# A change to a kernel

A Trainium2 kernel in raw Bass. Each change is traced through the code before it is run; then its result is given, and at the end why.

## The inputs

From the reference program:

~~~python
kernel_name = 'mk_adaln_d1_jaxref_r4_f8030c'
_drawn_inputs = setup_inputs
def setup_inputs(seed: int=0):
    np.random.seed(seed)
    _w = jnp.asarray
    def _L0_attn_setup():
        import jax, jax.numpy as jnp
        import numpy as np
        BATCH, SEQ, D_MODEL, D_STATE = (4, 1024, 512, 256)
        key = jax.random.key(seed)
        kx, kb, kc = jax.random.split(key, 3)
        x = jax.random.normal(kx, (BATCH, SEQ, D_MODEL), dtype=jnp.float32)
        B = jax.random.normal(kb, (D_STATE, D_MODEL), dtype=jnp.float32) * 0.01
        C = jax.random.normal(kc, (D_MODEL, D_STATE), dtype=jnp.float32) * 0.01
        D = jnp.zeros((D_MODEL,), dtype=jnp.float32)
        return {'x': x, 'B': B, 'C': C, 'D': D}
    _L0_attn_in = _L0_attn_setup()
    def _L0_ffn_setup():
        import jax, jax.numpy as jnp
        import numpy as np
        E = 8
        K = 2
        DIM = 512
        INTER = 352
        N_SHARED = 2
        STD = 0.02
        key = jax.random.key(seed)
        ks = jax.random.split(key, 9)
        B, S = (2, 512)
        return {'x': jax.random.normal(ks[0], (B, S, DIM), dtype=jnp.float32), 'gate_w': jax.random.normal(ks[1], (E, DIM), dtype=jnp.float32) * STD, 'router_bias': jnp.zeros((E,), dtype=jnp.float32), 'W1': jax.random.normal(ks[2], (E, DIM, INTER), dtype=jnp.float32) * STD, 'W3': jax.random.normal(ks[3], (E, DIM, INTER), dtype=jnp.float32) * STD, 'W2': jax.random.normal(ks[4], (E, INTER, DIM), dtype=jnp.float32) * STD, 'sw1': jax.random.normal(ks[5], (N_SHARED * INTER, DIM), dtype=jnp.float32) * STD, 'sw3': jax.random.normal(ks[6], (N_SHARED * INTER, DIM), dtype=jnp.float32) * STD, 'sw2': jax.random.normal(ks[7], (DIM, N_SHARED * INTER), dtype=jnp.float32) * STD}
    _L0_ffn_in = _L0_ffn_setup()
    _L0_c = _w((lambda *s: np.random.randn(*s).astype(np.float32) * 0.05)(1, 512))
    _L0_wmod = _w((lambda *s: np.random.randn(*s).astype(np.float32) * 0.05)(512, 6 * 512) * 512 ** (-0.5))
    _d = {'L0_attn_x': _L0_attn_in['x'], 'L0_attn_B': _L0_attn_in['B'], 'L0_attn_C': _L0_attn_in['C'], 'L0_attn_D': _L0_attn_in['D'], 'L0_ffn_gate_w': _L0_ffn_in['gate_w'], 'L0_ffn_router_bias': _L0_ffn_in['router_bias'], 'L0_ffn_W1': _L0_ffn_in['W1'], 'L0_ffn_W3': _L0_ffn_in['W3'], 'L0_ffn_W2': _L0_ffn_in['W2'], 'L0_ffn_sw1': _L0_ffn_in['sw1'], 'L0_ffn_sw3': _L0_ffn_in['sw3'], 'L0_ffn_sw2': _L0_ffn_in['sw2'], 'L0_c': _L0_c, 'L0_wmod': _L0_wmod}
    _x0 = _d['L0_attn_x']
    _d['L0_attn_x'] = jax.random.normal(jax.random.fold_in(jax.random.key(seed), 1), (1, 2048, 512), dtype=_x0.dtype)
    del _x0
    return _d
def setup_inputs(seed=0):
    import zlib
    import numpy as np
    out = dict(_drawn_inputs(seed))
    spreads = {'L0_attn_D': (0.0, 0.325), 'L0_ffn_router_bias': (0.0, 0.8)}
    factors = {'L0_attn_B': 6.532,
     'L0_attn_C': 6.521,
     'L0_ffn_gate_w': 8.0,
     'L0_ffn_W1': 7.96,
     'L0_ffn_W3': 7.806,
     'L0_ffn_W2': 7.794,
     'L0_ffn_sw1': 3.999,
     'L0_ffn_sw3': 3.911,
     'L0_ffn_sw2': 3.904}
    for name, (base, spread) in spreads.items():
        noise = np.random.default_rng([zlib.crc32(name.encode()), seed]).standard_normal(out[name].shape)
        drawn = base * np.exp(spread * noise) if base else spread * noise
        out[name] = jnp.asarray(drawn.astype(out[name].dtype))
    for name, factor in factors.items():
        out[name] = (out[name] * factor).astype(out[name].dtype)
    return out
~~~

## The kernel

This version passes the check below. Parts that the changes do not touch are left out, as marked.

~~~python
from contextlib import ExitStack
import concourse.bass as bass
from concourse import mybir
F32 = mybir.dt.float32
F32R = mybir.dt.float32r
BF16 = mybir.dt.bfloat16
I32 = mybir.dt.int32
U32 = mybir.dt.uint32
ALU = mybir.AluOpType
ACT = mybir.ActivationFunctionType
AX = mybir.AxisListType
P = 128
T, D, N, F, E = 2048, 512, 256, 352, 8
KD, KN = D // P, N // P
NT = T // P
NP = NT // 2
KF = -(-F // P)
FP = KF * P
UP = 2 * F
WSZ = KD * UP + KF * D
WDN = KD * UP
PIECES = [(0, WDN // 2), (WDN // 2, WDN), (WDN, WSZ)]
NW = len(PIECES)
SMAX = 2 * T // P + E
SMIN = 2 * T // P
# ... lines 26 to 31 stand in the diff
_sizes = [("ident", P), ("tri", P), ("ones", P), ("io", 2 * E), ("io8", 2 * E), ("eoff", E),
          ("steps", SMAX), ("thr", NT), ("even", SMAX // 2), ("jseq", E + 2), ("jseq0", E + 2),
# ... lines 34 to 41 left out
TB_ORDER = TB_NEED + SMAX + 1
# ... lines 43 to 46 left out
TB_PAR = TB_ITERS + 2
TBW = TB_PAR + E + 4
def build(nc, x, ccol, wmod, bt, ct, dvec, gwt, rb, w_all, consts, out):
    hs = nc.dram_tensor("hs_rows", (T, D), F32, kind="Internal").ap()
    xs = nc.dram_tensor("xs_rows", (E * R + P, D), F32, kind="Internal").ap()
    ys = nc.dram_tensor("ys_rows", (SMAX * P, D), F32, kind="Internal").ap()
    with ExitStack() as ctx:
        def sb(name, shape, dt=F32):
            return ctx.enter_context(nc.sbuf_tensor(name, shape, dt))
        def sem(name):
            return ctx.enter_context(nc.semaphore(name))
        bank = [ctx.enter_context(nc.psum_tensor(f"bank{i}", [P, 512], F32)) for i in range(8)]
        cst = sb("cst", [P, CW])
        def const(name):
            return cst[:, COL[name][0]:COL[name][1]]
        ident = const("ident")
# ... lines 63 to 70 stand in the diff
        bhi = sb("bhi", [P, KD, N], F32R)
        blo = sb("blo", [P, KD, N], F32R)
        chi = sb("chi", [P, KN, D], F32R)
        clo = sb("clo", [P, KN, D], F32R)
        gw = sb("gw", [P, KD, E])
        rbias = sb("rbias", [P, E])
        cols = sb("cols", [P, 2, KD])
        bsa = sb("bsa", [P, KN])
        c_in = sb("c_in", [P, KD])
        sil = sb("sil", [P, KD])
# ... lines 81 to 91 left out
        xtf = sb("xtf", [P, 2, D])
# ... lines 93 to 96 left out
        ve1 = sb("ve1", [P, 2])
        ve2 = sb("ve2", [P, 2])
# ... lines 99 to 104 stand in the diff
        rc = sb("rc", [P, 2, E])
        rm = sb("rm", [P, 2])
# ... lines 107 to 109 left out
        idx4 = [sb(f"idx4{b}", [P, 4], U32) for b in range(2)]
        sw = sb("sw", [P, 2, NT])
        den = sb("den", [P, NT])
        wts = sb("wts", [P, NT, 2])
        pos = sb("pos", [P, NT, 2])
# ... lines 115 to 127 left out
        xah, xal = sb("xah", [P, 2, D], F32R), sb("xal", [P, 2, D], F32R)
        xbh = thi[:, :, :].rearrange("p a b -> p (a b)").rearrange("p (b d) -> p b d", b=2)
        xbl = tlo[:, :, :].rearrange("p a b -> p (a b)").rearrange("p (b d) -> p b d", b=2)
        s1 = sb("s1", [P, F])
# ... lines 132 to 137 stand in the diff
        fbuf = mods[:, 2, :]
        btr = xtf[:, :, :].rearrange("p b d -> p (b d)").rearrange("p (k n) -> p k n", k=KD)
# ... lines 140 to 142 left out
        ring = [x_all[:, NT // 2 + r * KD:NT // 2 + (r + 1) * KD, :] for r in range(2)] + [
            raw[:, r * KD * D:(r + 1) * KD * D].rearrange("p (k n) -> p k n", k=KD) for r in range(2)]
        l_small = sem("l_small")
        l_gate = sem("l_gate")
# ... lines 147 to 149 left out
        l_w0 = [sem(f"l_w0{k}") for k in range(NW)]
        s_w0 = sem("s_w0")
# ... lines 152 to 158 left out
        s_ga, s_gb = sem("s_ga"), sem("s_gb")
# ... lines 160 to 171 left out
        s_tlo = sem("s_tlo")
# ... lines 173 to 176 left out
        s_xa, s_xb, s_xd = sem("s_xa"), sem("s_xb"), sem("s_xd")
        s_at = sem("s_at")
        s_x1 = sem("s_x1")
        s_u = sem("s_u")
        s_h2 = sem("s_h2")
        s_nat = sem("s_nat")
# ... lines 183 to 188 stand in the diff
        s_fa = sem("s_fa")
        s_scat = sem("s_scat")
# ... lines 191 to 193 left out
        w_hi, w_raw, w_ready = [sem(f"w_hi{k}") for k in range(NW)], sem("w_raw"), sem("w_ready")
        q = {}
        for sec in "ASC":
            for n in ("xt", "xhi", "xlo", "up", "silu", "g", "gt", "ghi", "glo", "dn", "y", "idx"):
                q[sec, n] = sem(f"{n}_{sec}")
            q[sec, "xin"] = [sem(f"xin{j}_{sec}") for j in range(2)]
            q[sec, "ydma"] = [sem(f"ydma{j}_{sec}") for j in range(2)]
# ... lines 201 to 204 left out
        def iterations(eng, body, first=0):
            for it in range(first, 5):
                body(it, it, it)
            with eng.Fori(5, NP) as it:
                body(it, 5, NP - 1)
            for it in range(NP, NP + 4):
                body(it, it, it)
        at = [0]
        def value(eng, v):
            if isinstance(v, int):
                return v
            at[0] += 1
# ... lines 217 to 228 stand in the diff
                n = eng.value_load(ti[0:1, TB_N + e:TB_N + e + 1], min_val=0, max_val=T)
                eng.dma_start(xs[bass.ds(n + e * R, P), :], zrow[:, :]).then_inc(done, 16)
# ... lines 231 to 246 left out
        def _(sp):
# ... lines 248 to 262 left out
            sp.dma_start(dbc, dvec.to_broadcast([P, D])).then_inc(l_attn, 16)
# ... lines 264 to 267 left out
            for k, (a, b) in enumerate(PIECES):
                sp.dma_start(raw[:, a:b], w_all[SHARED_A * P:(SHARED_A + 1) * P, a:b]).then_inc(l_w0[k], 16)
            tiles(1)
            sp.dma_start(gw[:, :, :], gwt).then_inc(l_gate, 16)
            sp.dma_start(rbias[:, :], rb.to_broadcast([P, E])).then_inc(l_gate, 16)
            sp.wait_ge(pchain, 3)
            sp.dma_start(ys[SMIN * P:, :].rearrange("(s p) d -> p s d", p=P),
                         zrow[:, :].unsqueeze(1).to_broadcast([P, SMAX - SMIN, D])).then_inc(s_pad, 16)
            sp.dma_start(xs[E * R:, :], zrow[:, :]).then_inc(s_pad, 16)
            sp.wait_ge(s_mod, 6)
# ... lines 278 to 293 stand in the diff
                    sp.dma_start(hs[bass.ds(p * 2 * P, 2 * P), :].rearrange("(b p) d -> p b d", p=P),
                                 h2[:, :, :]).then_inc(s_nat, 16)
# ... lines 296 to 298 left out
            def load(src, j, row):
                sp.dma_start(xin[:, j, :], src[bass.ds(row, P), :]).then_inc(q["S", "xin"][j], 16)
# ... lines 301 to 303 left out
            sp.wait_ge(s_scat, 64 * NP)
# ... lines 305 to 312 left out
            def next_b(i, j):
                row = row_of(i * 2 + (j + 3))
# ... lines 315 to 353 left out
            for j in range(2):
                sp.wait_ge(q["C", "ydma"][j], 16 * NP)
        @block.gpsimd
        def _(pool):
# ... lines 358 to 361 left out
            def fetch(row, off, slot_free):
# ... lines 363 to 369 stand in the diff
                for k in pieces:
                    a, b = PIECES[k]
                    pool.wait_ge(pchain, 3)
# ... lines 373 to 380 stand in the diff
                    pool.wait_ge(s_t, p * 2 + 2)
                    if lo > 1:
                        pool.wait_ge(s_xd, p)
# ... lines 384 to 390 left out
                    pool.tensor_tensor(xp, xp, tmpa[:, :, :], ALU.add).then_inc(s_xd, 1)
            def body(it, lo, hi):
# ... lines 393 to 410 left out
                    with_d(it, lo, hi)
# ... lines 412 to 441 stand in the diff
            pool.wait_ge(s_ga, 1)
# ... lines 443 to 461 left out
            with pool.Fori(3, jend) as n:
                row = table(n + (TB_ORDER - 1), 0, E)
                fin = table(n + (TB_FIN - 2), 1, SMAX)
                off = table(n + (TB_PAR), 0, WSZ)
# ... lines 466 to 473 left out
            def gather(i, j, first):
                known, used = value(pool, i * 4 + (2 * j + 2)), None if first else value(pool, i * 2 + (j - 1))
# ... lines 476 to 485 left out
            with pool.Fori(1, NP) as i:
# ... lines 487 to 489 left out
        def _(act):
            def hidden(p, j, lo):
                n = p * 2 + (j + 1)
# ... lines 493 to 499 stand in the diff
                act.activation(gth[:, :], bank[4 + j][:, 0:FP], ACT.Copy).then_inc(q["A", "ghi"], 1)
# ... lines 501 to 507 stand in the diff
                    act.wait_ge(s_tT, p + 1)
                    if lo > 1:
                        act.wait_ge(s_stp, p)
                    for j in range(2):
                        act.activation(thi[:, :, j * P:j * P + P],
                                       bank[2 + j][:, :].rearrange("p (k m) -> p k m", k=KD),
                                       ACT.Copy).then_inc(s_thi, 1)
# ... lines 515 to 517 left out
                if live(3, lo, hi):
                    p = it - 3
# ... lines 520 to 535 stand in the diff
                    act.wait_ge(s_stp, p + 1)
# ... lines 537 to 547 left out
                    act.activation(shi[:, :, :], st[:, :, :], ACT.Copy).then_inc(s_shi, 1)
                if is_last(lo):
# ... lines 550 to 555 stand in the diff
                m = WM[i]
# ... lines 557 to 561 left out
                modulation(i)
# ... lines 563 to 568 stand in the diff
            def high(i, j):
                act.wait_ge(q["S", "xt"], i * 2 + (j + 1))
                act.activation(xbh[:, j, :], bank[j][:, :], ACT.Copy).then_inc(q["S", "xhi"], 1)
            def result(i, j, first):
# ... lines 573 to 575 left out
                act.activation(ybuf[:, j, :], bank[5 + j][:, :], ACT.Copy).then_inc(q["S", "y"], 1)
            def step(i, j, c, end):
                first = isinstance(i, int) and end
                if first or not end:
                    if not first:
                        act.wait_ge(q["S", "up"], i * 2 + j)
# ... lines 582 to 598 left out
        def _(pe):
            def product(dst, pairs):
                n = len(pairs)
                for m, (ah, al, bh, bl) in enumerate(pairs):
                    pe.matmul(dst, ah, bh, start=(m == 0), stop=False)
                    pe.matmul(dst, ah, bl, start=False, stop=False)
                    mm = pe.matmul(dst, al, bh, start=False, stop=(m == n - 1))
                return mm
            def modulation(i):
# ... lines 608 to 610 left out
                for k in range(KD):
                    mm = pe.matmul(bank[i % 2][:, :], silb[k], ring[i % 4][:, k, :],
# ... lines 613 to 618 left out
            for j in range(2):
                for k in range(KD):
                    mm = pe.transpose(bank[4 + j][:, k * P:(k + 1) * P], mods[:, j, k * P:(k + 1) * P], ident)
# ... lines 622 to 625 left out
            for n in range(KN):
                for k in range(KD):
                    mm = pe.matmul(bank[6][:, n:n + 1], btr[:, k, n * P:(n + 1) * P],
                                   cols[:, 0, k:k + 1], start=(k == 0), stop=(k == KD - 1))
            mm.then_inc(s_bsaT, 1)
            def transposes(dst, src):
                for k in range(KD):
                    mm = pe.transpose(dst[:, k * P:(k + 1) * P], src[:, k * P:(k + 1) * P], ident)
                return mm
            def up(sec, i, j, off, there=None):
                xh, xl = (xah, xal) if sec == "A" else (xbh, xbl)
                pe.wait_ge(q[sec, "xlo"], i * 2 + (j + 1))
                for m in range(KD):
                    a = slice(m * P, (m + 1) * P)
# ... lines 640 to 648 stand in the diff
                mm.then_inc(q[sec, "up"], 1)
            def down(sec, i, j, off, to, there=None):
                pe.wait_ge(q[sec, "glo"], i * 2 + (j + 1))
                if there:
# ... lines 653 to 659 stand in the diff
                    pe.matmul(dst, gth[:, a], wl, start=False, stop=False)
                    mm = pe.matmul(dst, gtl[:, a], wh, start=False, stop=(m == KF - 1))
                mm.then_inc(q[sec, "dn"], 1)
            def turn_g(dst):
                for m in range(KF):
                    mm = pe.transpose(dst[:, m * P:(m + 1) * P], gbuf[:, m * P:(m + 1) * P], ident)
                return mm
            def body(it, lo, hi):
                if live(1, lo, hi):
                    p = it - 1
                    pe.wait_ge(s_t, p * 2 + 2)
                    if lo > 1:
                        pe.wait_ge(s_tlo, p * 2)
                    if lo > 3:
                        pe.wait_ge(q["A", "g"], (it - 4) * 2 + 2)
                    for j in range(2):
                        mm = transposes(bank[2 + j], tbuf[:, j, :])
                    mm.then_inc(s_tT, 1)
                if live(3, lo, hi):
                    p = it - 3
                    pe.wait_ge(s_h2, p * 2 + 2)
                    if lo > 3:
                        pe.wait_ge(q["A", "glo"], p * 2)
                    for j in range(2):
                        mm = transposes(bank[4 + j], h2[:, j, :])
                    mm.then_inc(s_h2T, 1)
                if live(2, lo, hi):
                    p = it - 2
                    pe.wait_ge(s_slo, p + 1)
                    if lo > 2:
                        pe.wait_ge(s_x1, p * 2)
                    if lo == 3:
                        pe.wait_ge(s_modc, 6)
                    if lo > 3:
                        pe.wait_ge(q["A", "y"], (it - 4) * 2 + 1)
                    for j in range(2):
                        t = slice(j * P, (j + 1) * P)
                        mm = product(bank[j][:, :], [(shi[:, n, t], slo[:, n, t], chi[:, n, :], clo[:, n, :])
                                                     for n in range(KN)])
                    mm.then_inc(s_at, 1)
                def last_tile():
# ... lines 701 to 733 stand in the diff
                    pe.matmul(bank[7][:, all_:all_ + E], ones_b[:, :], mask[:, 0, :], start=True, stop=False)
# ... lines 735 to 743 stand in the diff
                    p = it - 1
                    pe.wait_ge(s_thi, p * 2 + 2)
                    pe.wait_ge(s_tlo, p * 2 + 2)
                    if lo > 1:
                        pe.wait_ge(s_tanh, p * 2)
                    for n in range(KN):
                        t = slice(n * P, (n + 1) * P)
                        mm = product(bank[6][:, n * 2 * P:(n + 1) * 2 * P],
# ... lines 752 to 760 stand in the diff
                        pe.wait_ge(q["A", "y"], (it - 4) * 2 + 1)
# ... lines 762 to 767 stand in the diff
            pe.wait_ge(s_foldc, 1)
            pe.wait_ge(s_modc, 5)
            pe.wait_ge(l_gate, 32)
            body(2, 2, 2)
            pe.wait_ge(s_x1, 2)
# ... lines 773 to 786 left out
            def step(i, j, c, end):
                first, last = isinstance(i, int) and end, not isinstance(i, int) and end
                off = pe.snap(off_b[j], min_val=0, max_val=WSZ)
# ... lines 790 to 796 left out
                if not first:
                    off = pe.snap(off_b[1 - j], min_val=0, max_val=WSZ)
# ... lines 799 to 823 left out
        def _(dve):
# ... lines 825 to 843 left out
            def product_a(p, j, lo):
                n = p * 2 + (j + 1)
                dve.wait_ge(q["A", "silu"], n)
                if lo > 3 or j:
                    dve.wait_ge(q["A", "gt"], p * 2 + j)
                dve.tensor_tensor(gbuf[:, 0:F], s1[:, :], bank[3][:, 0:F], ALU.mult).then_inc(q["A", "g"], 1)
            def low_a(p, j, lo):
                dve.wait_ge(q["A", "ghi"], p * 2 + (j + 1))
                dve.tensor_tensor(gtl[:, :], bank[4 + j][:, 0:FP], gth[:, :].bitcast(F32),
                                  ALU.subtract).then_inc(q["A", "glo"], 1)
            def finish_a(p, j, lo):
                dve.wait_ge(q["A", "dn"], p * 2 + (j + 1))
# ... lines 856 to 865 stand in the diff
                for n in which:
                    if n == 0:
                        dve.wait_ge(s_sc, p + 1)
                        ins = dve.tensor_tensor(sel[:, :, :], sc[:, pair, :],
                                                rbias[:, :].unsqueeze(1).to_broadcast([P, 2, E]), ALU.add)
                    else:
                        dve.wait_ge(s_rt, p * KR + n)
                    if n in (1, 7):
                        ins = dve.tensor_reduce(rm[:, :], sel[:, :, :], AX.X, ALU.max)
                    if n in (2, 8):
                        ins = dve.tensor_tensor(ra[:, :, :], sel[:, :, :], of_both(rm), ALU.is_equal)
                    if n in (3, 9):
                        ins = dve.scalar_tensor_tensor(rc[:, :, :], ra[:, :, :], -float(E), io8, ALU.mult, ALU.add)
                    if n in (4, 10):
                        ins = dve.tensor_reduce(ri[:, :], rc[:, :, :], AX.X, ALU.min)
                    if n in (5, 11):
                        ins = dve.tensor_tensor(oh[n // 11][:, pair, :], io, of_both(ri), ALU.is_equal)
                    if n == 6:
                        ins = dve.scalar_tensor_tensor(sel[:, :, :], oh[0][:, pair, :], -BIG, sel[:, :, :],
                                                       ALU.mult, ALU.add)
                    if n == 12:
                        ins = dve.tensor_tensor(mask[:, :, :], oh[0][:, pair, :], oh[1][:, pair, :], ALU.add)
                    if n == 13:
                        dve.wait_ge(s_rank, p + 1)
                        ins = dve.tensor_tensor(rc[:, :, :], bank[7][:, 2 * E:4 * E].rearrange("p (t e) -> p t e", e=E),
                                                rbase[:, :].unsqueeze(1).to_broadcast([P, 2, E]), ALU.add)
                    if n == 14:
                        ins = dve.tensor_tensor(rbase[:, :], bank[7][:, 4 * E:5 * E], rbase[:, :], ALU.add)
                    if n in (15, 17):
                        ins = dve.tensor_tensor(ra[:, :, :], rc[:, :, :], oh[(n - 15) // 2][:, pair, :], ALU.mult)
# ... lines 896 to 904 stand in the diff
            S, J = SMAX, E + 2
# ... lines 906 to 941 left out
            def table_rest():
# ... lines 943 to 952 left out
                link(dve.tensor_scalar(ti[:, TB_OFF:TB_OFF + S + 1], tqi[:, :], float(WSZ), None, ALU.mult), False)
# ... lines 954 to 958 left out
                dve.tensor_copy(ti[:, TB_ORDER:TB_ORDER + J], tr[:, 1:1 + J])
# ... lines 960 to 973 stand in the diff
                    if lo > 1:
                        dve.wait_ge(s_stp, p)
                    for j in range(2):
                        t = slice(j * P, (j + 1) * P)
                        dve.tensor_tensor(tlo[:, :, t], bank[2 + j][:, :].rearrange("p (k m) -> p k m", k=KD),
                                          thi[:, :, t].bitcast(F32), ALU.subtract).then_inc(s_tlo, 1)
# ... lines 980 to 986 stand in the diff
                    p = it - 2
                    dve.wait_ge(s_at, p + 1)
                    dve.wait_ge(s_xd, p + 1)
                    for j in range(2):
                        xt = x_all[:, bass.ds(p * 2 + j, 1), :].rearrange("p a d -> p (a d)")
                        dve.tensor_tensor(xt, bank[j][:, :], xt, ALU.add).then_inc(s_x1, 1)
# ... lines 993 to 998 left out
                if live(2, lo, hi):
# ... lines 1000 to 1002 left out
                    dve.wait_ge(s_x1, done)
# ... lines 1004 to 1006 left out
                if live(0, lo, hi):
                    done = value(dve, it * 2 + 2)
# ... lines 1009 to 1012 left out
                if live(2, lo, hi):
                    done = value(dve, (it - 2) * 2 + 2)
                    dve.wait_ge(l_small, 32)
                    dve.wait_ge(s_bn2, done)
# ... lines 1017 to 1023 stand in the diff
                between(1)
                if live(2, lo, hi):
                    p = it - 2
                    dve.wait_ge(s_st2, p * 2 + 2)
                    if lo > 2:
                        dve.wait_ge(s_h2T, p)
                        dve.wait_ge(s_nat, p * 16)
                    for j in range(2):
                        xt = x_all[:, bass.ds(p * 2 + j, 1), :].rearrange("p a d -> p (a d)")
                        dve.scalar_tensor_tensor(h2[:, j, :], xt, mv2[:, j, 0:1], mods[:, 4, :],
                                                 ALU.subtract, ALU.mult).then_inc(s_u, 1)
# ... lines 1035 to 1053 left out
                if live(0, lo, hi):
# ... lines 1055 to 1058 left out
                    for j in range(2):
                        xt = x_all[:, bass.ds(it * 2 + j, 1), :].rearrange("p a d -> p (a d)")
                        dve.tensor_scalar(tbuf[:, j, :], xt, mv1[:, j, 0:1], rs1[:, j:j + 1],
                                          ALU.subtract, ALU.mult).then_inc(s_t, 1)
                        between(9 + 2 * j, 10 + 2 * j)
                else:
                    between(9, 10, 11, 12)
# ... lines 1066 to 1068 left out
                if live(1, lo, hi):
                    p = it - 1
                    dve.wait_ge(s_shi, p + 1)
# ... lines 1072 to 1089 stand in the diff
            link(dve.tensor_copy(rbase[:, :], const("eoff")))
            link(dve.tensor_copy(ti[:, TB_PAR:TB_PAR + E + 4], const("par")[0:1, :]))
            dve.wait_ge(s_colT, 1)
            for j in range(2):
                cv = bank[4 + j][:, :].rearrange("p (k m) -> p k m", k=KD)[:, :, 0]
# ... lines 1095 to 1097 left out
            for k in range(KD):
# ... lines 1099 to 1110 left out
            dve.tensor_tensor(clo[:, :, :], cga[:, :, :], chi[:, :, :].bitcast(F32), ALU.subtract).then_inc(s_foldc, 1)
            body(1, 1, 1)
# ... lines 1113 to 1118 stand in the diff
            guard(5, xtf, s_gb)
            dve.wait_ge(s_gb, 1)
            link(dve.memset(gbuf[:, F:FP], 0.0))
# ... lines 1122 to 1125 left out
            with dve.Fori(5, NP) as it:
                body(it, 5, NP - 1)
# ... lines 1128 to 1174 left out
            def step(i, j, c, end):
                first, last = isinstance(i, int) and end, not isinstance(i, int) and end
# ... lines 1177 to 1184 left out
                dve.tensor_tensor(gbuf[:, 0:F], s1[:, :], bank[3][:, 0:F], ALU.mult).then_inc(q["S", "g"], 1)
# ... lines 1186 to 1204 left out
def kernel(L0_attn_x, L0_attn_B, L0_attn_C, L0_attn_D, L0_ffn_gate_w, L0_ffn_router_bias, L0_ffn_W1,
# ... lines 1206 to 1219 left out
    s1, s3, s2 = (np.asarray(a) for a in (L0_ffn_sw1, L0_ffn_sw3, L0_ffn_sw2))
# ... lines 1221 to 1259 left out
~~~

## The check

Each version is built for the chip and then run in the instruction-level simulator with its race detector on. The run must end, and the outputs must be finite and agree with the reference within bounds. A version can fail by a data race, a semaphore race, a deadlock, NaN or inf, wrong values, a read of memory that it has not written, or a refusal by the build. The simulator fills memory that was never written with NaN and refuses most reads of bytes that still belong to an earlier tile. The race detector takes semaphore waits and drains, with what follows from them, as order. Queue order serves between TensorE's matmuls and transposes, except in the row-tile case below; on another engine it does not order a compute instruction's write after an earlier compute instruction's read, whatever the distance. It also counts as data races, when nothing orders them, two engines on one PSUM bank and 32-partition quadrant, reads included; two matmuls from different row tiles of one tiling mode into one bank and quadrant; and two Pool instructions in which different Q7 cores both read or both write the same 16 partitions, the cores being counted from each operand's start partition. A wait on an engine's compute instruction covers its earlier compute instructions. Most reads of SBUF or PSUM bytes last written under another tensor's name are refused, padding included.

## Change 1, to the kernel above

~~~diff
--- before.py
+++ after.py
@@ -26,6 +26,8 @@
 R = T + P
 PAD_ACT = 3
 KR = 20
+UPA = UP + E
+SH = KD * E
 SHARED_A, SHARED_B = E + 1, E
 EPS = 1e-5
 BIG = 3.0e38
@@ -63,8 +65,8 @@
         tri_b = sb("tri_b", [P, P], BF16)
         ones_b = sb("ones_b", [P, P], BF16)
         x_all = sb("x_all", [P, NT, D])
-        whi = sb("whi", [P, 2 * WSZ], F32R)
-        wlo = sb("wlo", [P, 2 * WSZ], F32R)
+        whi = sb("whi", [P, SH + 2 * WSZ], F32R)
+        wlo = sb("wlo", [P, SH + 2 * WSZ], F32R)
         raw = sb("raw", [P, WSZ])
         mods = sb("mods", [P, 6, D])
         a12 = sb("a12", [P, 2, D])
@@ -99,6 +101,7 @@
         rs1 = sb("rs1", [P, 2])
         rs2 = sb("rs2", [P, 2])
         sc = sb("sc", [P, NT, E])
+        lg = sb("lg", [P, NT, E])
         oh = [sb("oh1", [P, NT, E]), sb("oh2", [P, NT, E])]
         sel = sb("sel", [P, 2, E])
         ra = sb("ra", [P, 2, E])
@@ -132,6 +135,7 @@
         gbuf = sb("gbuf", [P, FP])
         gth, gtl = sb("gth", [P, FP], F32R), sb("gtl", [P, FP], F32R)
         big3 = sb("big3", [P, SMAX * E + 8])
+        whi_a, wlo_a = (w[:, 0:KD * UPA].rearrange("p (k c) -> p k c", c=UPA) for w in (whi, wlo))
         xin = h2
         ybuf = tmpa
         hrow = [mods[:, 0:2, :], tmpa[:, :, :]]
@@ -183,6 +187,8 @@
         s_h2T = sem("s_h2T")
         s_xtf = sem("s_xtf")
         s_gate = sem("s_gate")
+        s_lg = sem("s_lg")
+        s_gwh, s_gwl = sem("s_gwh"), sem("s_gwl")
         s_sc = sem("s_sc")
         s_rt = sem("s_rt")
         s_hrow = [sem("s_hrow"), sem("s_hrow_last")]
@@ -217,12 +223,20 @@
             reg = eng.alloc_register(f"value{at[0]}")
             eng.reg_mov(reg, v)
             return reg
+        def of_slot_a(w, w_a, k):
+            a, b = PIECES[k]
+            if k < NW - 1:
+                h = KD // (NW - 1)
+                return w_a[:, h * k:h * k + h, E:UPA], raw[:, a:b].rearrange("p (k c) -> p k c", c=UP)
+            return w[:, SH + a:SH + b], raw[:, a:b]
         def pairs_of_b(eng):
             return eng.value_load(ti[0:1, TB_ITERS:TB_ITERS + 1], min_val=NP - 2, max_val=SMAX // 2 - 2) + 2
         def is_last(lo):
             return int(lo == NP + 2)
         def live(lag, lo, hi):
             return lo - lag >= 0 and hi - lag < NP
+        def routes(lo, hi):
+            return lo - 4 >= 0 and hi - 4 < NP - 1
         def pad(eng, first, end, done):
             eng.wait_ge(s_cnt, 1)
             for e in range(first, end):
@@ -278,16 +292,19 @@
             for g in range(2, 4):
                 tiles(g)
             def body(it, lo, hi):
-                if live(3, lo, hi):
-                    p = it - 3
+                if routes(lo, hi):
+                    p = it - 4
                     left = value(sp, p * 64)
                     sp.wait_ge(s_nat, p * 16 + 16)
-                    if is_last(lo):
-                        sp.wait_ge(s_xd, NP)
-                    elif lo > 3:
+                    if lo > 4:
                         sp.wait_ge(s_scat, left)
-                    sp.dma_start(hrow[is_last(lo)], hs[bass.ds(p * 2 * P, 2 * P), :].rearrange("(b p) d -> p b d", p=P)
-                                 ).then_inc(s_hrow[is_last(lo)], 16)
+                    sp.dma_start(hrow[0], hs[bass.ds(p * 2 * P, 2 * P), :].rearrange("(b p) d -> p b d", p=P)
+                                 ).then_inc(s_hrow[0], 16)
+                if is_last(lo):
+                    sp.wait_ge(s_nat, NP * 16)
+                    sp.wait_ge(s_xd, NP)
+                    sp.dma_start(hrow[1], hs[(NP - 1) * 2 * P:NP * 2 * P, :].rearrange("(b p) d -> p b d", p=P)
+                                 ).then_inc(s_hrow[1], 16)
                 if live(2, lo, hi):
                     p = it - 2
                     sp.wait_ge(s_h2, p * 2 + 2)
@@ -363,7 +380,7 @@
                 pool.dma_start(raw[:, :], w_all[bass.ds(row * P, P), :]).then_inc(w_raw, 16)
                 slot_free()
                 for k, (a, b) in enumerate(PIECES):
-                    pool.dma_start(whi[:, bass.ds(off + a, b - a)], w_all[bass.ds(row * P, P), a:b],
+                    pool.dma_start(whi[:, bass.ds(off + (SH + a), b - a)], w_all[bass.ds(row * P, P), a:b],
                                    max_dma_last_dim=8192).then_inc(w_hi[k], 16)
             def low(n, off, pieces=range(NW)):
                 raw_there, hi_there = value(pool, n * 16), value(pool, n * 16)
@@ -373,8 +390,9 @@
                     if k == 0:
                         pool.wait_ge(w_raw, raw_there)
                     pool.wait_ge(w_hi[k], hi_there)
-                    pool.tensor_tensor(wlo[:, bass.ds(off + a, b - a)], raw[:, a:b],
-                                       whi[:, bass.ds(off + a, b - a)].bitcast(F32), ALU.subtract).then_inc(w_ready, 1)
+                    pool.tensor_tensor(wlo[:, bass.ds(off + (SH + a), b - a)], raw[:, a:b],
+                                       whi[:, bass.ds(off + (SH + a), b - a)].bitcast(F32),
+                                       ALU.subtract).then_inc(w_ready, 1)
             def with_d(it, lo, hi):
                 if live(1, lo, hi):
                     p = it - 1
@@ -412,30 +430,29 @@
                 if lo == hi == 3:
                     pool.wait_ge(w_ready, NW)
                     fetch(0, WSZ, lambda: None)
-                def scatter():
-                    p = it - 3
-                    landed, known = value(pool, p * 16 + 16), value(pool, p * KR + KR)
+                def scatter(p, last):
+                    landed, known = 16 if last else value(pool, p * 16 + 16), value(pool, p * KR + KR)
                     pool.wait_ge(s_fold, 1)
-                    pool.wait_ge(s_hrow[is_last(lo)], 16 if is_last(lo) else landed)
+                    pool.wait_ge(s_hrow[last], landed)
                     pool.wait_ge(s_rt, known)
                     for j in range(2):
                         for k in range(2):
                             pool.indirect_dma_start(
-                                xs[:, :], bass.IndirectOffsetOnAxis(ap=idx4[is_last(lo)][:, 2 * j + k:2 * j + k + 1],
-                                                              axis=0),
-                                hrow[is_last(lo)][:, j, :], None).then_inc(s_scat, 16)
+                                xs[:, :], bass.IndirectOffsetOnAxis(ap=idx4[last][:, 2 * j + k:2 * j + k + 1], axis=0),
+                                hrow[last][:, j, :], None).then_inc(s_scat, 16)
                 def add_shared(p, j):
                     pool.wait_ge(q["A", "y"], p * 2 + (j + 1))
                     xt = x_all[:, bass.ds(p * 2 + j, 1), :].rearrange("p a d -> p (a d)")
                     pool.tensor_tensor(xt, xt, fbuf, ALU.add).then_inc(s_fa, 1)
                 if live(4, lo, hi):
                     add_shared(it - 4, 1)
-                if live(3, lo, hi) and is_last(lo):
-                    scatter()
+                if is_last(lo):
+                    scatter(it - 4, 0)
+                    scatter(it - 3, 1)
                 if live(3, lo, hi):
                     add_shared(it - 3, 0)
-                if live(3, lo, hi) and not is_last(lo):
-                    scatter()
+                if routes(lo, hi) and not is_last(lo):
+                    scatter(it - 4, 0)
                 if lo in (NP, NP + 1):
                     low(1, WSZ, [[0, 1], [2]][lo - NP])
             body(0, 0, 0)
@@ -493,7 +510,10 @@
                 act.wait_ge(q["A", "up"], n)
                 if lo > 3 or j:
                     act.wait_ge(q["A", "g"], p * 2 + j)
-                act.activation(s1[:, :], bank[2][:, 0:F], ACT.Silu).then_inc(q["A", "silu"], 1)
+                act.activation(s1[:, :], bank[2][:, E:E + F], ACT.Silu).then_inc(q["A", "silu"], 1)
+                if not is_last(lo):
+                    act.activation(lg[:, bass.ds(p * 2 + j, 1), :].rearrange("p a e -> p (a e)"), bank[2][:, 0:E],
+                                   ACT.Copy).then_inc(s_lg, 1)
                 act.wait_ge(q["A", "gt"], n)
                 if lo > 3 or j:
                     act.wait_ge(q["A", "dn"], p * 2 + j)
@@ -501,7 +521,7 @@
             def first_weights(k):
                 a, b = PIECES[k]
                 act.wait_ge(l_w0[k], 16)
-                act.activation(whi[:, a:b], raw[:, a:b], ACT.Copy).then_inc(s_w0, 1)
+                act.activation(*of_slot_a(whi, whi_a, k), ACT.Copy).then_inc(s_w0, 1)
             def body(it, lo, hi):
                 if live(1, lo, hi):
                     p = it - 1
@@ -520,16 +540,15 @@
                     act.wait_ge(s_h2T, p + 1)
                     if lo > 3:
                         act.wait_ge(q["A", "up"], p * 2)
-                        act.wait_ge(s_gate, p)
-                    else:
-                        act.wait_ge(s_gb, 1)
                     for j in range(2):
                         act.activation(xah[:, j, :], bank[4 + j][:, :], ACT.Copy).then_inc(q["A", "xhi"], 1)
-                        act.activation(xtf[:, j, :], bank[4 + j][:, :], ACT.Copy).then_inc(s_xtf, 1)
-                    act.wait_ge(s_gate, p + 1)
-                    act.activation(sc[:, bass.ds(p * 2, 2), :],
-                                   bank[7][:, 0:2 * E].rearrange("p (b e) -> p b e", b=2),
-                                   ACT.Sigmoid).then_inc(s_sc, 1)
+                        if is_last(lo):
+                            act.activation(xtf[:, j, :], bank[4 + j][:, :], ACT.Copy).then_inc(s_xtf, 1)
+                    if is_last(lo):
+                        act.wait_ge(s_gate, 1)
+                        act.activation(sc[:, bass.ds(p * 2, 2), :],
+                                       bank[7][:, 0:2 * E].rearrange("p (b e) -> p b e", b=2),
+                                       ACT.Sigmoid).then_inc(s_sc, 1)
                     hidden(p, 0, lo)
                 if live(1, lo, hi):
                     p = it - 1
@@ -550,6 +569,11 @@
                     pad(act, E - PAD_ACT, E, s_pad_act)
                 if live(3, lo, hi):
                     hidden(it - 3, 1, lo)
+                    if not is_last(lo):
+                        p = it - 3
+                        act.wait_ge(s_lg, p * 2 + 2)
+                        act.activation(sc[:, bass.ds(p * 2, 2), :], lg[:, bass.ds(p * 2, 2), :],
+                                       ACT.Sigmoid).then_inc(s_sc, 1)
             act.wait_ge(l_small, 32)
             act.activation(sil[:, :], c_in[:, :], ACT.Silu).then_inc(s_sil, 1)
             def modulation(i):
@@ -563,6 +587,8 @@
             body(1, 1, 1)
             first_weights(2)
             modulation(4)
+            act.wait_ge(l_gate, 32)
+            act.activation(whi_a[:, :, 0:E], gw[:, :, :], ACT.Copy).then_inc(s_gwh, 1)
             body(2, 2, 2)
             modulation(5)
             iterations(act, body, 3)
@@ -640,9 +666,12 @@
                     if there and m % (KD // 2) == 0:
                         pe.wait_ge(w_ready, there[m // (KD // 2)])
                     for h in range(2):
-                        w = off + (m * UP + h * F)
-                        wh, wl = whi[:, bass.ds(w, F)], wlo[:, bass.ds(w, F)]
-                        dst = bank[2 + h][:, 0:F]
+                        if sec == "A":
+                            w, n = m * UPA + h * (E + F), F + (1 - h) * E
+                        else:
+                            w, n = off + (SH + m * UP + h * F), F
+                        wh, wl = whi[:, bass.ds(w, n)], wlo[:, bass.ds(w, n)]
+                        dst = bank[2 + h][:, 0:n]
                         pe.matmul(dst, xh[:, j, a], wh, start=(m == 0), stop=False)
                         pe.matmul(dst, xh[:, j, a], wl, start=False, stop=False)
                         mm = pe.matmul(dst, xl[:, j, a], wh, start=False, stop=(m == KD - 1))
@@ -653,7 +682,7 @@
                     pe.wait_ge(w_ready, there)
                 for m in range(KF):
                     a = slice(m * P, (m + 1) * P)
-                    w = off + (WDN + m * D)
+                    w = off + (SH + WDN + m * D)
                     wh, wl = whi[:, bass.ds(w, D)], wlo[:, bass.ds(w, D)]
                     dst = bank[to + j][:, :]
                     pe.matmul(dst, gth[:, a], wh, start=(m == 0), stop=False)
@@ -701,33 +730,8 @@
                     if lo > 4:
                         pe.wait_ge(q["A", "y"], (it - 4) * 2)
                     down("A", it - 4, 1, 0, 0)
-                if is_last(lo):
-                    last_tile()
-                if live(3, lo, hi):
-                    p = it - 3
-                    pe.wait_ge(s_xtf, p * 2 + 2)
-                    if lo > 3:
-                        pe.wait_ge(s_sc, p)
-                        pe.wait_ge(s_rt, (it - 4) * KR + 15)
-                    for j in range(2):
-                        for k in range(KD):
-                            mm = pe.matmul(bank[7][:, j * E:(j + 1) * E], xtf[:, j, k * P:(k + 1) * P],
-                                           gw[:, k, :], start=(k == 0), stop=(k == KD - 1))
-                    mm.then_inc(s_gate, 1)
-                    if lo == hi == 3:
-                        pe.wait_ge(w_ready, NW)
-                if live(3, lo, hi):
-                    if live(1, lo, hi):
-                        pe.wait_ge(s_tlo, (it - 1) * 2 + 2)
-                    if lo > 3:
-                        pe.wait_ge(q["A", "g"], (it - 3) * 2)
-                    up("A", it - 3, 0, 0)
-                if live(2, lo, hi):
-                    pe.wait_ge(s_x1, (it - 2) * 2 + 2)
-                if live(4, lo, hi) and not is_last(lo):
-                    last_tile()
-                def ranks():
-                    pe.wait_ge(s_rt, (it - 3) * KR + 13)
+                def ranks(p):
+                    pe.wait_ge(s_rt, p * KR + 13)
                     at_, all_ = 2 * E, 4 * E
                     pe.matmul(bank[7][:, at_:at_ + 2 * E], tri_b[:, :], mask[:, :, :], start=True, stop=False)
                     pe.matmul(bank[7][:, at_ + E:at_ + 2 * E], ones_b[:, :], mask[:, 0, :], start=False, stop=True)
@@ -735,9 +739,36 @@
                     pe.matmul(bank[7][:, all_:all_ + E], ones_b[:, :], mask[:, 1, :],
                               start=False, stop=True).then_inc(s_rank, 1)
                 if is_last(lo):
-                    ranks()
+                    last_tile()
+                    ranks(it - 4)
+                    pe.wait_ge(s_xtf, 2)
+                    pe.wait_ge(s_rt, (it - 4) * KR + 15)
+                    for j in range(2):
+                        for k in range(KD):
+                            mm = pe.matmul(bank[7][:, j * E:(j + 1) * E], xtf[:, j, k * P:(k + 1) * P],
+                                           gw[:, k, :], start=(k == 0), stop=(k == KD - 1))
+                    mm.then_inc(s_gate, 1)
                 if live(3, lo, hi):
-                    pe.wait_ge(s_xtf, (it - 3) * 2 + 2)
+                    if lo == hi == 3:
+                        pe.wait_ge(w_ready, NW)
+                        pe.wait_ge(s_gwl, 1)
+                    if live(1, lo, hi):
+                        pe.wait_ge(s_tlo, (it - 1) * 2 + 2)
+                    if lo > 3:
+                        pe.wait_ge(q["A", "g"], (it - 3) * 2)
+                        pe.wait_ge(s_lg, (it - 3) * 2)
+                    up("A", it - 3, 0, 0)
+                if live(2, lo, hi):
+                    pe.wait_ge(s_x1, (it - 2) * 2 + 2)
+                if live(4, lo, hi) and not is_last(lo):
+                    last_tile()
+                if is_last(lo):
+                    ranks(it - 3)
+                if live(3, lo, hi):
+                    if is_last(lo):
+                        pe.wait_ge(s_xtf, 2)
+                    else:
+                        pe.wait_ge(q["A", "xhi"], (it - 3) * 2 + 2)
                     pe.wait_ge(q["A", "g"], (it - 3) * 2 + 1)
                     turn_g(bank[4]).then_inc(q["A", "gt"], 1)
                 if live(1, lo, hi):
@@ -752,9 +783,9 @@
                                      [(bhi[:, k, t], blo[:, k, t], thi[:, k, :], tlo[:, k, :]) for k in range(KD)])
                     mm.then_inc(s_stp, 1)
                 if live(3, lo, hi):
+                    if not is_last(lo):
+                        pe.wait_ge(s_lg, (it - 3) * 2 + 1)
                     up("A", it - 3, 1, 0)
-                    if not is_last(lo):
-                        ranks()
                 if live(3, lo, hi):
                     p = it - 3
                     if lo > 3:
@@ -762,6 +793,8 @@
                     down("A", p, 0, 0, 0)
                     pe.wait_ge(q["A", "g"], p * 2 + 2)
                     turn_g(bank[5]).then_inc(q["A", "gt"], 1)
+                if routes(lo, hi) and not is_last(lo):
+                    ranks(it - 4)
             pe.wait_ge(s_fold, 1)
             body(1, 1, 1)
             modulation(4)
@@ -856,10 +889,8 @@
                 if lo > 3 or j:
                     dve.wait_ge(s_fa, p * 2 + j)
                 dve.tensor_tensor(fbuf, bank[j][:, :], mods[:, 5, :], ALU.mult).then_inc(q["A", "y"], 1)
-            def route(it, lo, hi, *which):
-                if not live(3, lo, hi):
-                    return
-                p = it - 3
+            def route(p, lo, *which):
+                last = isinstance(p, int) and p == NP - 1
                 pair = bass.ds(p * 2, 2)
                 def of_both(t):
                     return t[:, :].unsqueeze(2).to_broadcast([P, 2, E])
@@ -896,9 +927,9 @@
                     if n in (16, 18):
                         ins = dve.tensor_reduce(pos[:, pair, (n - 16) // 2], ra[:, :, :], AX.X, ALU.add)
                     if n == 19:
-                        if lo > 3 and not is_last(lo):
+                        if lo > 4 and not last:
                             dve.wait_ge(s_scat, p * 64)
-                        rows_of_pair = idx4[is_last(lo)][:, :].rearrange("p (t k) -> p t k", k=2)
+                        rows_of_pair = idx4[last][:, :].rearrange("p (t k) -> p t k", k=2)
                         ins = dve.tensor_scalar(rows_of_pair, pos[:, pair, :], 0.0, None, ALU.add)
                     ins.then_inc(s_rt, 1)
             r0 = slice(0, 1)
@@ -960,14 +991,13 @@
                 dve.tensor_scalar(ti[:, TB_FIN:TB_FIN + J], tr[:, 1 + J:1 + 2 * J], 1.0, None,
                                   ALU.max).then_inc(s_tab, 1)
             def first_weights(k):
-                a, b = PIECES[k]
                 dve.wait_ge(s_w0, k + 1)
-                dve.tensor_tensor(wlo[:, a:b], raw[:, a:b], whi[:, a:b].bitcast(F32),
-                                  ALU.subtract).then_inc(w_ready, 1)
+                (low_, raw_), (high_, _) = of_slot_a(wlo, wlo_a, k), of_slot_a(whi, whi_a, k)
+                dve.tensor_tensor(low_, raw_, high_.bitcast(F32), ALU.subtract).then_inc(w_ready, 1)
             def body(it, lo, hi):
                 def between(*which):
-                    if not is_last(lo):
-                        route(it, lo, hi, *which)
+                    if routes(lo, hi) and not is_last(lo):
+                        route(it - 4, lo, *which)
                 if live(1, lo, hi):
                     p = it - 1
                     dve.wait_ge(s_thi, p * 2 + 2)
@@ -980,7 +1010,10 @@
                 if live(3, lo, hi):
                     p = it - 3
                     for j in range(2):
-                        dve.wait_ge(s_xtf, p * 2 + (j + 1))
+                        if is_last(lo):
+                            dve.wait_ge(s_xtf, j + 1)
+                        else:
+                            dve.wait_ge(q["A", "xhi"], p * 2 + (j + 1))
                         dve.tensor_tensor(xal[:, j, :], bank[4 + j][:, :], xah[:, j, :].bitcast(F32),
                                           ALU.subtract).then_inc(q["A", "xlo"], 1)
                 if live(2, lo, hi):
@@ -1017,7 +1050,8 @@
                     for j in range(2):
                         dve.bn_aggr(mv2[:, j, :], bn2[:, j, :]).then_inc(s_st2, 1)
                 if is_last(lo):
-                    route(it, lo, hi, *range(13))
+                    route(it - 4, lo, *range(KR))
+                    route(it - 3, lo, *range(13))
                 between(0)
                 if live(3, lo, hi):
                     product_a(it - 3, 0, lo)
@@ -1072,18 +1106,16 @@
                     dve.tensor_tensor(slo[:, :, :], st[:, :, :], shi[:, :, :].bitcast(F32),
                                       ALU.subtract).then_inc(s_slo, 1)
                 if is_last(lo):
-                    route(it, lo, hi, *range(13, KR))
+                    route(it - 3, lo, *range(13, KR))
                     low_a(it - 3, 0, lo)
                     table_rows()
                 if live(3, lo, hi):
                     product_a(it - 3, 1, lo)
-                between(13, 14, 15)
                 if live(3, lo, hi):
                     finish_a(it - 3, 0, lo)
-                between(16)
                 if live(3, lo, hi):
                     low_a(it - 3, 1, lo)
-                between(17, 18, 19)
+                between(*range(13, KR))
                 if is_last(lo):
                     table_rest()
             body(0, 0, 0)
@@ -1113,6 +1145,9 @@
             first_weights(2)
             dve.wait_ge(s_foldc, 1)
             dve.wait_ge(l_gate, 32)
+            dve.wait_ge(s_gwh, 1)
+            dve.tensor_tensor(wlo_a[:, :, 0:E], gw[:, :, :], whi_a[:, :, 0:E].bitcast(F32),
+                              ALU.subtract).then_inc(s_gwl, 1)
             dve.wait_ge(s_modc, 5)
             body(2, 2, 2)
             dve.wait_ge(s_modc, 6)
~~~

### Trace

1. The diff, hunk by hunk.
   - Constants `UPA = 712` and `SH = 32`.
   - `whi` and `wlo` grow by 32 columns, and `lg` [P,16,8] is new. Growth is 128+128+512 = 768 bytes per partition.
   - Views `whi_a`/`wlo_a` are [P,4,712]. New semaphores are `s_lg`, `s_gwh`, `s_gwl`.
   - Helpers `of_slot_a` and `routes`.
   - SP: the `hrow[0]` load lags 4 instead of 3; the last pair is loaded separately.
   - Pool: fetch/low offsets gain SH; `scatter(p, last)`.
   - ACT: silu reads `bank[2][:, E:E+F]`; a copy of `bank[2][:, 0:E]` into `lg` is added; `xtf` and the `bank[7]` sigmoid run in the last trip only; the sigmoid otherwise reads `lg`; gate weights are split into `whi_a`.
   - PE: section A's `up` takes 360+352 columns; `ranks(p)` moves; the gate matmul runs in the last trip only; `s_lg` waits are added.
   - DVE: routing lags 4, `wlo_a` gate columns are written, and waits on `xhi` replace those on `s_xtf`.

2. Layout. WDN = 2816, WSZ = 4352, and KD*UPA = 2848 = SH + WDN. Slot A's up part fills 0..2848 and its down part 2848..4384. Slot B begins at SH+4352 = 4384 and ends at 8736 = SH+2*WSZ. `of_slot_a` pairs `[P,2,704]` with `[P,2,704]`. In `up`, h=0 reads m*712..+360 (gate and first half), and h=1 reads m*712+360..+352. Banks 2 and 3 hold 360 and 352 fp32 columns, within 512. The geometry closes. The space total cannot be formed from the printed lines.

3. Who writes the gate columns first? ACT executes `act.wait_ge(l_gate, 32)` and then writes `whi_a[:, :, 0:E]`. DVE waits `s_gwh` 1 and writes `wlo_a`. PE waits `s_gwl` 1 at it=3, before the first `up`. ACT reaches the split after `modulation(4)`, and DVE holds there before body 2. ACT needs no later DVE work visible in the printed lines. This closes.

4. Trip ranges. `routes` holds for it = 4..10, so p = 0..6. Pair 7 is handled at it=10 by the `is_last` branches. The Fori covers it = 5..7 with lo=5, so `lo > 4` waits on `s_scat` there; it=4 needs no such wait. `s_hrow[0]` reaches 16*(p+1), and `s_hrow[1]` reaches 16.

5. Does `s_nat` become ambiguous, now that store p+1 may be issued before SP waits for p*16+16? Store p+1 waits on `s_h2`. DVE starts writing `h2` for pair p+1 only after `dve.wait_ge(s_nat, p * 16)`, which for that pair means 16*(p+1). Store p has therefore landed in full before store p+1 is issued. This closes.

6. Last trip, it=10, for a cycle. `s_sc` 7 comes from ACT at it=9. DVE runs route(6) steps 0..12. PE `last_tile()` needs glo 14 from it=9, then `ranks(6)` needs `s_rt` 133. DVE steps 13..19 follow. PE waits `s_rt` 135 and computes the gate, ACT makes `s_sc` 8, and DVE runs route(7) to step 12. PE does up(7,0), for which `s_lg` 14 has been reached (pairs 0..6), and then `ranks(7)` with `s_rt` 153. ACT `hidden(7,0)` feeds g 15. No cycle appears.

7. Bank 7. `ranks(p)` waits `s_rt` p*20+13, which follows the preceding pair's DVE reads at steps 13 and 14. The last gate matmul waits 135, after both reads for pair 6. The sigmoid read of `bank[7]` precedes `s_sc` 8, which precedes `s_rt` 153 and the last `ranks`. This closes.

8. Bank 2 has a new reader. In `hidden`, ACT issues
   `act.activation(s1[:, :], bank[2][:, E:E + F], ACT.Silu).then_inc(q["A", "silu"], 1)` and afterwards
   `act.activation(lg[...], bank[2][:, 0:E], ACT.Copy).then_inc(s_lg, 1)`.
   In section A's body PE writes bank 2 in three places: `up(…,0)`, `up(…,1)`, and the transposes `transposes(bank[2 + j], tbuf[:, j, :])` at the head of the body.

9. The two `up` writers. up(p,1) waits `s_lg` p*2+1, covering copy (p,0). up(p,0) waits `s_lg` p*2, covering copy (p-1,1). Both close. In the last trip no copy is made, and up(7,1) follows g 15, which follows silu 15.

10. The transposes: does anything put copy (it-4, 1) before them? Their waits are `s_t`, `s_tlo` at p*2, and `q["A", "g"]` at `(it - 4) * 2 + 2`. Take it=4:
    - `s_t` 8 concerns `tbuf` of pair 3, which DVE writes in trip 3 before `product_a(0, 1)`.
    - `s_tlo` 6 is from pair 2, early in trip 3.
    - `g` 2 comes from `product_a(0, 1)`, whose ACT wait is `silu` 2.

    ACT increments silu 2 before it issues the copy, so a wait on silu covers silu and earlier ACT work, not the later copy.

11. Could PE's end of trip 3 supply the order? It runs up(0,1), then down(0,0), waits g 2, does `turn_g(bank[5])` and increments gt. `ranks` is absent at it=3. In trip 5 the preceding `ranks(0)` waits `s_rt` 13, step 12 of route 0, issued by DVE before `product_a(1, 1)`. None depends on an ACT instruction after silu (p,1). ghi (p,1), which does follow the copy, reaches PE first through `glo` p*2+2. That is waited for by the `h2` transposes and by the down of tile 1, both after the bank 2 transposes in PE order. The `s_lg` wait in `up(it-3, 0)` is later as well.

12. The accesses conflict. ACT reads `bank[2]` columns 0..8 on all partitions while PE's transposes write columns 0..512 of the same bank. The Trainium skill's page "PSUM — Partial Sum Buffer" has a TensorE write and a ScalarE read of one bank and quadrant collide without arbitration. The actual delay through DVE's multiply and `turn_g` may separate them in time, but no semaphore does. Every trip with both `live(1)` and a previous copy repeats this: it = 4..8.

13. Remaining places. The `xtf` write at it=10 lost its direct `s_gb` wait. DVE waits `s_gb` 1 before its later trips, and the `h2` and `s_h2T` chain carries that to ACT. The `lg` read for the sigmoid waits `s_lg` p*2+2. Gate precision is now a three-product hi/lo split, with only low-times-low dropped, so near ties in the top two are the only exposure.

14. Weighing. Geometry, counts and the last trip hold. The missing order is between ACT's copy of `bank[2][:, 0:E]` for the second tile and PE's transposes into `bank[2]` one trip later, first at it=4. The `g` wait was enough while silu was the last reader of that bank; now it is not. The race detector goes by order, not by elapsed time, so the forecast is a data race on PSUM bank 2.

Verdict before the run: it fails with a data race (chance of passing: 6 in 100).

### Result

The version failed with a data race.

~~~text
PsumBankConflict: PSUM bank conflict (core 0): PE WRITE(bank2) and the earlier Activation READ(bank2) both use PSUM bank 2, partitions 0-31, and nothing orders them: the earlier instruction is Activation instruction #33 and engine PE is only synchronized with Activation instructions through #32.
Prior Instruction I-1208 : ACT Activation out=[dt.float32@lg_set+8:[[128, 128], [1, 8]]] in=[dt.float32@bank2_set:[[512, 128], [1, 8]], 0, 1, 0] func=ActivationFunctionType.Copy  update:S[s_lg]++1
Current Instruction I-1957 :  PE Matmult wait:S[g_A]>=2 out=[dt.float32@bank2_set:[[512, 128], [1, 128]]] in=[dt.float32@cst_set:[[532, 128], [1, 128]], dt.float32@tbuf_set:[[1024, 128], [1, 128]]] start_tensor_calc=True stop_tensor_calc=True is_transpose=True tile_size=(128, 128) tile_position=(0, 0) 
~~~

## Trying a fix

Steps 10 to 12 found it. PE instruction I-1957 is the transpose into `bank2`, waiting `g_A` 2; ACT instruction #33, I-1208, is the `lg` copy that increments `s_lg`. PE is synchronized only through #32. The transposes need `s_lg` at `(it - 4) * 2 + 2`, while the `g` wait still protects bank 3.

~~~diff
--- before.py
+++ after.py
@@ -702,4 +702,5 @@
                     if lo > 3:
                         pe.wait_ge(q["A", "g"], (it - 4) * 2 + 2)
+                        pe.wait_ge(s_lg, (it - 4) * 2 + 2)
                     for j in range(2):
                         mm = transposes(bank[2 + j], tbuf[:, j, :])
~~~

At it = 4 to 8 the new wait counts both copies of pair it-4, which ACT issues one trip earlier, before its wait for `gt`; no cycle follows. The copy of tile 1 is then ordered before the transposes, and the other bank 2 writers already wait on `s_lg`. The simulator stopped at the first conflict, so later trips, left-out aliases of `whi` and near ties under the split gate remain risks, but the printed orders hold. Chance of passing: 79 in 100.

The patched version passed the check.

The run confirms that the ordering was what was missing; the patched version was not run on a chip. The patch cures the fault and gives up only the possible overlap of the `lg` copy with the transposes. "The other bank 2 writers already wait on `s_lg`" is too wide: in section A, `up(0,0)` skips that wait under `if lo > 3`, and no copy comes before it; `up(7,1)` skips it under `if not is_last(lo)`, and needs none, since the last trip makes no copy and `up(7,0)` has waited for all 14 earlier ones. No other printed place needs mending.

## Why change 1 failed

The deciding rule is the check's: a wait on an engine's compute instruction covers that one and earlier compute instructions, not a later one. Before the change Silu was ACT's last read of bank 2 for a tile, so the `g` wait protected the transposes. The hazard is real, but the eight-column copy directly follows the Silu and may end before DVE's 352-column multiply; whether a chip collides was not tried.

The trace in hindsight. The forecast was right, and by the reported cause. Step 10 decided it, and step 11 ruled out the other routes. The passing run of the patched version also settles, for the simulator, the doubts closed in steps 5, 6, 7 and 9 and the precision doubt in step 13: the patch adds one wait and nothing else. Step 2 formed no space total because lines are left out; the build accepted the layout. Step 13 is inexact in two places, neither of which changed the forecast. The removed `s_gb` wait stood in the branch for it=3, not at it=10; and the split serves the gate of pairs 0 to 6 only, since pair 7 keeps the `bank[7]` matmul of `xtf` and `gw`.

To carry over. When a change adds a read of a PSUM bank or other buffer after the instruction whose increment frees it, check that every later writer, including one in the next trip, is ordered after the new read, by a wait on it, by an explicit drain, or by what follows from other waits and drains.
